# A change to a kernel

A Trainium2 kernel in raw Bass. Each change is traced through the code before it is run; then its result is given, and at the end why.

## The inputs

From the reference program:

~~~python
kernel_name = 'mk_adaln_d1_jaxref_r8_065c93'
~~~

The reference program's inputs, by name, type and shape:

~~~text
L0_attn_hidden_states: float32 [4, 1024, 128]
L0_attn_q_a: float32 [16, 128, 64]
L0_attn_q_b: float32 [16, 64, 8]
L0_attn_k_a: float32 [16, 128, 64]
L0_attn_k_b: float32 [16, 64, 8]
L0_attn_v_w: float32 [128, 128]
L0_attn_v_b: float32 [128]
L0_attn_o_w: float32 [128, 128]
L0_attn_o_b: float32 [128]
L0_ffn_gate_w: float32 [128, 8]
L0_ffn_bias: float32 [8]
L0_ffn_up_w: float32 [8, 128, 512]
L0_ffn_up_b: float32 [8, 512]
L0_ffn_down_w: float32 [8, 512, 128]
L0_ffn_down_b: float32 [8, 128]
L0_ffn_sw_up: float32 [128, 512]
L0_ffn_sb_up: float32 [512]
L0_ffn_sw_down: float32 [512, 128]
L0_ffn_sb_down: float32 [128]
L0_c: float32 [4, 128]
L0_wmod: float32 [128, 768]
~~~

## The kernel

This version passes the check below. Parts that the changes do not touch are left out, as marked.

~~~python
import concourse.bass as bass
from concourse import mybir
# ... lines 3 to 8 stand in the diff
B, T, D, H, R = 4, 1024, 128, 16, 64
HD = D // H
P = 128
TT = T // P
NT = B * TT
CH = 512
NC = B * T // CH
HG = 4
NG = H // HG
# ... lines 18 to 23 stand in the diff
KB = KA + 3
SCALE = float(HD) ** -0.5
# ... lines 26 to 39 left out
NR = len(ROWS)
# ... lines 41 to 44 left out
LEAD = 12
XR = 3
PR = 4
# ... lines 48 to 50 left out
    row_at = NR + LEAD
# ... lines 52 to 119 left out
XBANK = exp_banks()
SLOT_BYTES = 18 * 16
PART_BYTES = 3 * 16
PV_FREE = PR
# ... lines 124 to 129 stand in the diff
            return ctx.enter_context(nc.sbuf_tensor(name, shape, dt))
        def sem(name):
            return ctx.enter_context(nc.semaphore(name))
# ... lines 133 to 140 stand in the diff
        hT = sb("hT", [P, 2, CH])
        qf = sb("qf", [P, 2, CH])
        rest = sb("rest", [P, 2, CH])
        parts = sb("parts", [P, 2, 3, CH], BF16)
        o_sb = sb("o_sb", [P, 2, CH])
# ... lines 146 to 155 left out
        ident = sb("ident", [P, P])
# ... lines 157 to 159 left out
        ones16 = sb("ones16", [16, T], BF16)
        wq = sb("wq", [P, D])
        wk = sb("wk", [P, D])
        wv = sb("wv", [P, D])
        wo = sb("wo", [P, D])
# ... lines 165 to 170 left out
        wm = sb("wm", [P, 6 * D])
        modT = sb("modT", [P, 6, B])
        modc = sb("modc", [P, 2])
        gates = sb("gates", [P, 2, B, D])
        gw = sb("gw", [P, E])
        gb_sb = sb("gb_sb", [1, E])
        ub = sb("ub", [P, NE, IT])
        db_sb = sb("db_sb", [NE, D])
        score = sb("score", [P, NT, E])
        below = sb("below", [P, E, E])
        rank = sb("rank", [P, NT, E])
        wsum = sb("wsum", [P, NT])
        wts = sb("wts", [P, NT, NE])
        st2 = sb("st2", [P, NT, 6])
# ... lines 185 to 190 stand in the diff
        qaT_sb = probs[:, 0:1024].rearrange("p (n d) -> p n d", n=8)
        kaT_sb = probs[:, 1024:2048].rearrange("p (n d) -> p n d", n=8)
        qbd = probs[:, 2048:2176].rearrange("p (n d) -> p n d", n=8)
# ... lines 194 to 211 stand in the diff
        waited_pool = sem("waited_pool")
        waited_dve = sem("waited_dve")
# ... lines 214 to 225 left out
        silu_done = sem("silu_done")
# ... lines 227 to 234 stand in the diff
        var_done = sem("var_done")
# ... lines 236 to 242 left out
        vg_done = sem("vg_done")
# ... lines 244 to 248 left out
        exp_done = sem("exp_done")
        tri_done = sem("tri_done")
        pv_done = sem("pv_done")
        out_copied = sem("out_copied")
        rden_done = sem("rden_done")
        ffn_loaded = sem("ffn_loaded")
        bias_loaded = sem("bias_loaded")
# ... lines 256 to 263 left out
        h2_filled = sem("h2_filled")
# ... lines 265 to 267 left out
        route_step = sem("route_step")
        wts_done = sem("wts_done")
        wt_filled = sem("wt_filled")
# ... lines 271 to 283 stand in the diff
        def batches(eng, body):
# ... lines 285 to 290 stand in the diff
            return NU * (NG * b + q) + PV_FREE
        def exps(b, q, u):
            return NX * (NG * b + q) + sum(COLS_PER_UNIT[:u + 1]) + XR
        @block.sync
        def _(sp):
# ... lines 296 to 304 left out
            sp.dma_start(ob_sb[:, :], o_b).then_inc(small_loaded, 16)
            sp.dma_start(gw[:, :], gate_w).then_inc(small_loaded, 16)
            sp.dma_start(gb_sb[:, :], gate_b).then_inc(small_loaded, 16)
            sp.dma_start(x_sb[:, TT:NT, :], xt[:, TT:NT, :]).then_inc(x_rest, 16)
            sp.dma_start(ub[:, 0:E, :], up_b).then_inc(bias_loaded, 16)
# ... lines 310 to 315 stand in the diff
                    dst = parts_dram[bass.ds(b, 1), side, part, :, :, CH * c:CH * c + CH]
                    sp.dma_start(dst.rearrange("b h d t -> (b h d) t"), parts[:, side, part, :])\
# ... lines 318 to 340 left out
            def body(b, last):
                for s in PLAN[last]:
# ... lines 343 to 351 left out
                    if not last and s == ("exp", 1, 8, 0):
                        for side in range(2):
                            sp.wait_ge(parts_stored[side], 2 * PART_BYTES * (b + 2))
                        sp.wait_ge(exp_filled, NX * (NG * b + 1))
                        load_slot(b + 1, 0)
                if not last:
                    sp.wait_ge(exp_filled, NX * NG * (b + 1))
                    load_slot(b + 1, NG - 1)
# ... lines 360 to 375 stand in the diff
            pool.memset(identb[:, :], 0.0).then_inc(consts_zeroed, 1)
# ... lines 377 to 379 left out
            pool.memset(vg[:, :, :, :, :], 0.0).then_inc(consts_zeroed, 1)
            pool.wait_ge(consts_zeroed, 6)
            for m in (ident, identb):
                pool.affine_select(out=m[:, :], in_=m[:, :], compare_op=ALU.not_equal, fill=1.0, base=0,
                                   pattern=[[-1, P]], channel_multiplier=1).then_inc(consts_made, 1)
            pool.affine_select(out=maskb[:, :], in_=maskb[:, :], compare_op=ALU.is_ge, fill=NEG, base=0,
                               pattern=[[-1, P]], channel_multiplier=1).then_inc(consts_made, 1)
# ... lines 387 to 392 stand in the diff
                pool.tensor_tensor(rstd[:, c, :], rstd[:, c, :], mhalf[:, 0:4], ALU.pow).then_inc(rstd_done, 1)
# ... lines 394 to 437 left out
            def body(b, last):
                for s in PLAN[last]:
                    if s[0] == "exp":
# ... lines 441 to 444 left out
                        if u in DIAG and k == COLS_PER_UNIT[u] - 1:
                            pool.wait_ge(exp_done, exps(b, q, u))
                            pool.sem_inc(waited_pool, 1)
                            pool.affine_select(out=pr4[:, u % PR, :, 0:P], in_=pr4[:, u % PR, :, 0:P],
                                               compare_op=ALU.is_ge, fill=0.0, base=0,
                                               pattern=[[0, HG], [1, P]], channel_multiplier=-1)\
# ... lines 451 to 459 left out
                if not last:
                    pool.wait_ge(turn_free, turn(b, last, ("prep", "v", 1)) + 1)
                    pool.wait_ge(pv_done, units(b, NG - 1))
                    group_v(b + 1, 0)
# ... lines 464 to 469 stand in the diff
            act.dma_start(kaT_sb, kaT).then_inc(lowrank_loaded, 16)
# ... lines 471 to 526 left out
            for c in range(NC):
                b = c // 2
                act.wait_ge(h2_filled, c + 1)
                act.activation(h2T[:, CH * c:CH * c + CH], ps[4 + c % 2][:, :], ACT.Identity,
                               bias=modT[:, 3, b:b + 1], scale=modT[:, 4, b:b + 1]).then_inc(h2_done, 1)
# ... lines 532 to 551 stand in the diff
            pe.wait_ge(lowrank_loaded, 16 * 6)
            for side, (a, bd) in enumerate(((qaT_sb, qbd), (kaT_sb, kbd))):
                for n in range(8):
                    m = mm(ps[0][:, D * side + 16 * n:D * side + 16 * n + 16], a[:, n, :], bd[:, n, :],
                           start=True, stop=True)
            m.then_inc(qk_folded, 1)
# ... lines 558 to 566 stand in the diff
            pe.wait_ge(ones_made, 2)
            pe.wait_ge(ones_stored, 48)
            def prep(b, c, what, t):
# ... lines 570 to 572 left out
                if what == "norm":
                    pe.wait_ge(norm_done, m + 1)
                    for n in range(4):
                        last = tr(turn_bank[:, P * n:P * n + P], xn[:, c, n, :], ident[:, :])
# ... lines 577 to 674 left out
            for c in range(NC):
# ... lines 676 to 678 left out
                for n in range(4):
                    m = tr(ps[4 + c % 2][:, P * n:P * n + P], xn2[:, 4 * c + n, :], ident[:, :])
                m.then_inc(h2_filled, 1)
            for n in range(NT):
                pe.wait_ge(h2_done, n // 4 + 1)
# ... lines 684 to 691 stand in the diff
                for n in range(4):
                    m = tr(ps[c % 2][0:NE, P * n:P * n + P], wts[:, 4 * c + n, :], ident[:, :])
                m.then_inc(wt_filled, 1)
                if c >= 2:
                    pe.wait_ge(acc_started, c - 1)
                pe.wait_ge(wt_copied, c + 1)
                for n in range(4):
                    m = mm(ps[2 + c % 2][:, P * n:P * n + P], wT[:, c % 2, P * n:P * n + P], db_sb[:, :],
# ... lines 700 to 723 stand in the diff
            dve.memset(ones16[:, :], 1.0).then_inc(ones_made, 1)
            dve.memset(ones[:, :], 1.0).then_inc(ones_made, 1)
            def stat(b, c):
                m = 2 * b + c
                for t in range(4):
                    ins = dve.bn_stats(stats[:, c, t, :], x_sb[:, bass.ds(TT * b + 4 * c + t, 1), :].rearrange(
# ... lines 730 to 733 left out
                for t in range(4):
                    ins = dve.bn_aggr(mv[:, c, t, :], stats[:, c, t, :])
# ... lines 736 to 760 left out
            dve.tensor_copy(wq[:, :], ps[0][:, 0:D]).then_inc(qk_copied, 1)
            dve.tensor_copy(wk[:, :], ps[0][:, D:2 * D]).then_inc(qk_copied, 1)
            dve.wait_ge(mod_filled, 1)
            dve.tensor_copy(modT[:, :, :], ps[1][:, 0:6 * B].rearrange("p (j b) -> p j b", j=6)).then_inc(mod_step, 1)
            dve.wait_ge(mod_step, 1)
# ... lines 766 to 771 stand in the diff
                dve.tensor_scalar(sign_flat[:, j], ps[2 + j][:, :], 0.0, 2.0, ALU.is_ge, ALU.mult).then_inc(mod_step, 1)
            dve.wait_ge(mod_step, 4)
            for j in range(2):
                dve.scalar_tensor_tensor(out=gate_flat[:, j], in0=sign_flat[:, j], scalar=-1.0, in1=ps[2 + j][:, :],
                                         op0=ALU.add, op1=ALU.mult).then_inc(mod_step, 1)
# ... lines 777 to 779 left out
            dve.scalar_tensor_tensor(out=gate_flat[:, :], in0=sign_flat[:, :], scalar=-1.0, in1=gate_flat[:, :],
                                     op0=ALU.add, op1=ALU.mult).then_inc(mod_step, 1)
# ... lines 782 to 790 stand in the diff
                i, c0, w, h0, nh = ROWS[f]
                n = NR * (NG * b + q) + f
                dve.wait_ge(row_filled, n + 1)
                dve.tensor_reduce(rowmax[:, q % 2, h0:h0 + nh, i, c0 // CH], row_bank[f % 2][:, 0:w * nh].rearrange(
                    "p (h s) -> p h s", h=nh), AX.X, ALU.max).then_inc(row_free, 1)
# ... lines 796 to 861 left out
            dve.tensor_tensor(equal, equal, below[:, :, :].unsqueeze(1).broadcast_to([P, NT, E, E]), ALU.mult)\
                .then_inc(route_step, 1)
            dve.wait_ge(route_step, 5)
            dve.tensor_tensor(larger, larger, equal, ALU.add).then_inc(route_step, 1)
# ... lines 866 to 925 stand in the diff
# ... lines 926 to 931 left out
    arrays = dict(
# ... lines 933 to 937 left out
        sw_up=a["ffn_sw_up"], sb_up=a["ffn_sb_up"].reshape(IT, P).T, sw_down=a["ffn_sw_down"],
# ... lines 939 to 947 left out
~~~

## The check

Each version is built for the chip and then run in the instruction-level simulator with its race detector on. The run must end, and the outputs must be finite and agree with the reference within bounds. A version can fail by a data race, a semaphore race, a deadlock, NaN or inf, wrong values, a read of memory that it has not written, or a refusal by the build. The simulator fills memory that was never written with NaN and refuses most reads of bytes that still belong to an earlier tile.

## Change 1, to the kernel above

~~~diff
--- before.py
+++ after.py
@@ -3,6 +3,8 @@
 from contextlib import ExitStack
 F32 = mybir.dt.float32
 BF16 = mybir.dt.bfloat16
+U32 = mybir.dt.uint32
+I32 = mybir.dt.int32
 ALU = mybir.AluOpType
 ACT = mybir.ActivationFunctionType
 AX = mybir.AxisListType
@@ -18,6 +20,14 @@
 E, I = 8, 512
 NE = E + 1
 IT = I // P
+F32_ROW = D + 2
+W_COL, DEST_COL = D, D + 1
+SLOTS = 256
+ST = SLOTS // P
+MOST = B * T // SLOTS
+NS = 2 * MOST + E - 1
+NOWHERE = 1 << 20
+SCHUNK = 4
 EPS = 1e-5
 NEG = -1.0e30
 KA = 9 * HD
@@ -124,6 +134,8 @@
 def adaln_block(nc, x, qaT, kaT, qb, kb, vwT, owT, v_b, o_b, cT, wmod, gate_w, gate_b,
                 up_w, up_b, down_w, down_b, sw_up, sb_up, sw_down, sb_down, out):
     parts_dram = nc.dram_tensor("qk_parts", [B, 2, 3, H, HD, T], BF16).ap()
+    routed_dram = nc.dram_tensor("routed_rows", [NS * SLOTS, F32_ROW], F32).ap()
+    result_dram = nc.dram_tensor("routed_results", [2 * B * T, D], F32).ap()
     ctx = ExitStack()
     with ctx:
         def sb(name, shape, dt=F32):
@@ -133,8 +145,7 @@
         x_sb = sb("x_sb", [P, NT, D])
         y_all = sb("y_all", [P, NT, D])
         v_all = sb("v_all", [P, NT, D])
-        QS = sb("QS", [P, NG * HG * T], BF16)
-        KS = sb("KS", [P, NG * HG * T], BF16)
+        QK = sb("QK", [P, 2 * NG * HG * T], BF16)
         probs = sb("probs", [P, PR * HG * CH])
         vg = sb("vg", [P, 2, TT, HG, 32])
         xn = sb("xn", [P, 2, 4, D])
@@ -185,6 +196,17 @@
         mv2 = sb("mv2", [P, NT, 2])
         rs2 = sb("rs2", [P, NT])
         amax = sb("amax", [P, 2, 4])
+        scale_row = sb("scale_row", [P, B, D])
+        empty_row = sb("empty_row", [P, F32_ROW])
+        earlier = sb("earlier", [P, P])
+        tile_start = sb("tile_start", [P, MOST])
+        tile_number = sb("tile_number", [1, NS])
+        expert_tiles = sb("expert_tiles", [P, 3, E])
+        expert_f = sb("expert_f", [1, NS])
+        expert_of = sb("expert_of", [1, NS], I32)
+        row_at = sb("row_at", [P, 2, NT], U32)
+        ubr = sb("ubr", [P, 4, IT])
+        QS, KS = QK[:, 0:NG * HG * T], QK[:, NG * HG * T:2 * NG * HG * T]
         QS4 = QS[:, :].rearrange("p (g h t) -> p g h t", g=NG, h=HG)
         KS4 = KS[:, :].rearrange("p (g h t) -> p g h t", g=NG, h=HG)
         pr4 = probs[:, :].rearrange("p (s h t) -> p s h t", s=PR, h=HG)
@@ -194,18 +216,45 @@
         kbd = probs[:, 2176:2304].rearrange("p (n d) -> p n d", n=8)
         siluB = probs[:, 2304:2304 + B * P].rearrange("p (b m) -> p b m", b=B)
         gsign = probs[:, 2816:2816 + 2 * B * D].rearrange("p (j b d) -> p j b d", j=2, b=B)
-        uw = QS[:, 0:NE * I * 2].bitcast(F32).rearrange("p (e i) -> p e i", e=NE)
-        dw = KS[:, 0:NE * I * 2].bitcast(F32).rearrange("p (e c h) -> p e c h", e=NE, c=IT)
-        spare = QS[:, NE * I * 2:].bitcast(F32)
-        wT = spare[0:NE, 0:2 * CH].rearrange("e (s t) -> e s t", s=2)
-        fin = spare[:, 2 * CH:4 * CH].rearrange("p (s n d) -> p s n d", s=2, n=4)
+        qk = QK[:, :].bitcast(F32)
+        rows_end = NT * 2 * F32_ROW
+        h2rows = qk[:, 0:rows_end].rearrange("p (n r d) -> p n r d", n=NT, r=2)
+        routed = qk[:, 0:2 * NT * D].rearrange("p (r n d) -> p r n d", r=2, n=NT)
+        at = rows_end + E * I
+        uw = qk[:, rows_end:at].rearrange("p (e i) -> p e i", e=E)
+        shared_uw = qk[:, at:at + I]
+        shared_dw = qk[:, at + I:at + 2 * I].rearrange("p (c h) -> p c h", c=IT)
+        at += 2 * I
+        larger = QK[:, 2 * at:2 * at + NT * E * E].rearrange("p (n e f) -> p n e f", n=NT, e=E)
+        equal = QK[:, 2 * at + NT * E * E:2 * at + 2 * NT * E * E].rearrange("p (n e f) -> p n e f", n=NT, e=E)
+        fin = qk[:, at:at + 2 * CH].rearrange("p (s n d) -> p s n d", s=2, n=4)
+        shift_row = wm[:, 0:B * D].rearrange("p (b d) -> p b d", b=B)
+        not_first = wm[:, B * D:B * D + E * NT].rearrange("p (e n) -> p e n", e=E)
+        ones128 = wo
+        by_rank = xn[:, :, :, :].rearrange("p a n d -> p (a n d)").rearrange("p (a n e) -> p a n e", a=4, n=NT)
+        qf_flat = qf[:, :, :].rearrange("p a t -> p (a t)")
+        chosen = qf_flat[:, 0:NT * E].rearrange("p (n e) -> p n e", n=NT)
+        position = qf_flat[:, NT * E:2 * NT * E].rearrange("p (n e) -> p n e", n=NT)
+        totals = qf_flat[:, NT * E:2 * NT * E].rearrange("p (e n) -> p e n", e=E)
+        running = qf_flat[:, 2 * NT * E:3 * NT * E].rearrange("p (e n) -> p e n", e=E)
+        before_tile = qf_flat[:, 3 * NT * E:4 * NT * E].rearrange("p (e n) -> p e n", e=E)
+        picked = wk[:, 0:4 * NT].rearrange("p (a n) -> p a n", a=4)
+        filled = wq[:, 0:E * MOST].rearrange("p (e k) -> p e k", e=E)
+        past = ones16[0:1, 0:2 * NS * E].bitcast(F32).rearrange("p (k e) -> p k e", k=NS)
+        dw = v_all[:, :, :].rearrange("p (e c) h -> p e c h", e=E)
+        wT = rest[0:NE, :, :]
         yT = probs[:, 0:NT * P]
-        xn2 = probs[:, NT * P:2 * NT * P].rearrange("p (n d) -> p n d", n=NT)
-        h2T = v_all[:, :, :].rearrange("p n d -> p (n d)")
+        h2T = probs[:, NT * P:2 * NT * P]
+        xn2 = h2rows[:, :, 0, 0:D]
         acc = y_all
         hact = probs[:, 0:2 * IT * CH].rearrange("p (s c t) -> p s c t", s=2, c=IT)
-        larger = probs[:, 4096:4096 + NT * E * E].rearrange("p (n e f) -> p n e f", n=NT, e=E)
-        equal = probs[:, 6144:6144 + NT * E * E].rearrange("p (n e f) -> p n e f", n=NT, e=E)
+        vg_flat = vg[:, :, :, :, :].rearrange("p s j h d -> p (s j h d)")
+        ur = vg_flat[:, 0:2 * I].rearrange("p (s i) -> p s i", s=2)
+        dr = vg_flat[:, 2 * I:4 * I].rearrange("p (s c h) -> p s c h", s=2, c=IT)
+        slot_rows = parts[:, :, :, :].rearrange("p s a t -> p (s a t)")[:, 0:2 * SCHUNK * ST * F32_ROW].bitcast(F32)\
+            .rearrange("p (s t d) -> p s t d", s=SCHUNK, t=ST)
+        slotT = hT[:, :, 0:SLOTS]
+        slot_out = o_sb[:, :, :].rearrange("p a t -> p (a t)").rearrange("p (s t d) -> p s t d", s=SCHUNK, t=ST)
         ps = [ctx.enter_context(nc.psum_tensor(f"bank{n}", [P, CH], F32)) for n in range(8)]
         row_bank, exp_bank, out_bank, turn_bank = ps[0:2], ps[2:5], ps[5:7], ps[7]
         turn_b16 = turn_bank[0:3 * HG * TT, 0:P // 2].bitcast(BF16)
@@ -227,8 +276,10 @@
         qk_folded = sem("qk_folded")
         qk_copied = sem("qk_copied")
         mod_filled = sem("mod_filled")
+        o_folded = sem("o_folded")
         mod_step = sem("mod_step")
         mod_done = sem("mod_done")
+        modrow_done = sem("modrow_done")
         turn_filled = sem("turn_filled")
         turn_free = sem("turn_free")
         stat_step = sem("stat_step")
@@ -271,13 +322,39 @@
         wt_copied = sem("wt_copied")
         bias_filled = sem("bias_filled")
         acc_started = sem("acc_started")
-        up_filled = sem("up_filled")
-        act_done = sem("act_done")
-        down_filled = sem("down_filled")
-        acc_done = sem("acc_done")
+        prefilled = sem("prefilled")
+        route_consts = sem("route_consts")
+        chosen_ready = sem("chosen_ready")
+        counted = sem("counted")
+        shared_loaded = sem("shared_loaded")
+        totals_done = sem("totals_done")
+        table_done = sem("table_done")
+        positions_done = sem("positions_done")
+        row_weight_done = sem("row_weight_done")
+        dest_made = sem("dest_made")
+        scaled_rows = sem("scaled_rows")
+        h2rows_done = sem("h2rows_done")
+        second_rows = sem("second_rows")
+        rows_sent = sem("rows_sent")
+        shared_up = sem("shared_up")
+        shared_gelu = sem("shared_gelu")
+        shared_down = sem("shared_down")
+        shared_copied = sem("shared_copied")
+        slot_rows_loaded = [sem(f"slot_rows_loaded{k}") for k in range(SCHUNK)]
+        slotT_filled = sem("slotT_filled")
+        slotT_copied = sem("slotT_copied")
+        up_copied = sem("up_copied")
+        down_copied = sem("down_copied")
+        slot_gelu = sem("slot_gelu")
+        slot_up = sem("slot_up")
+        slot_down = sem("slot_down")
+        slot_weighted = sem("slot_weighted")
+        results_sent = [sem(f"results_sent{k}") for k in range(SCHUNK)]
+        results_loaded = [sem(f"results_loaded{c}") for c in range(NC)]
+        rank0_added = sem("rank0_added")
         fin_step = sem("fin_step")
         fin_done = sem("fin_done")
-        stored = sem("stored")
+        stored = [sem(f"stored{cc}") for cc in range(2)]
         block = ctx.enter_context(nc.Block())
         xt = x.rearrange("(n p) d -> p n d", p=P)
         ot = out.rearrange("(n p) d -> p n d", p=P)
@@ -285,6 +362,14 @@
             with eng.Fori(0, B - 1) as b:
                 body(b, False)
             body(B - 1, True)
+        def slot_tiles(eng, step):
+            for k in range(SCHUNK):
+                step(0, k, False)
+            with eng.Fori(1, NS // SCHUNK) as turn_of_ring:
+                for k in range(SCHUNK):
+                    step(turn_of_ring, k, False)
+            for k in range(NS % SCHUNK):
+                step(NS // SCHUNK, k, True)
         def turn(b, last, step):
             return TURN0 + LOOP_TURNS * b + TURN[last][step]
         def units(b, q):
@@ -310,6 +395,9 @@
             sp.dma_start(ub[:, E, :], sb_up).then_inc(bias_loaded, 16)
             sp.dma_start(db_sb[0:E, :], down_b).then_inc(bias_loaded, 16)
             sp.dma_start(db_sb[E:NE, :], sb_down).then_inc(bias_loaded, 16)
+            sp.wait_ge(route_consts, 6)
+            sp.dma_start(routed_dram.rearrange("(n p) d -> p n d", p=P),
+                         empty_row[:, :].unsqueeze(1).broadcast_to([P, NS * ST, F32_ROW])).then_inc(prefilled, 16)
             def store_parts(b, c, side):
                 sp.wait_ge(split_done, 2 * (2 * b + c) + side + 1)
                 for part in range(3):
@@ -360,16 +448,34 @@
             batches(sp, body)
             sp.wait_ge(exp_filled, NX * NG * B)
             sp.wait_ge(row_filled, NR * NG * B)
-            sp.dma_start(uw[:, 0:E, :], up_w).then_inc(ffn_loaded, 16)
-            sp.dma_start(uw[:, E, :], sw_up).then_inc(ffn_loaded, 16)
+            sp.dma_start(shared_uw, sw_up).then_inc(shared_loaded, 16)
+            sp.dma_start(shared_dw, sw_down.rearrange("(c p) h -> p c h", p=P)).then_inc(shared_loaded, 16)
+            sp.dma_start(uw, up_w).then_inc(ffn_loaded, 16)
+            sp.wait_ge(vg_done, NG * B)
             for e in range(E):
                 sp.dma_start(dw[:, e, :, :], down_w[e, :, :].rearrange("(c p) h -> p c h", p=P)).then_inc(ffn_loaded, 16)
-            sp.dma_start(dw[:, E, :, :], sw_down.rearrange("(c p) h -> p c h", p=P)).then_inc(ffn_loaded, 16)
+            sp.wait_ge(rows_sent, 16 * 2 * NT)
+            rd = routed_dram.rearrange("(n t p) d -> p n t d", t=ST, p=P)
+            def load(j, k, peeled):
+                if not isinstance(j, int) or j > 0:
+                    sp.wait_ge(results_sent[k], 16 * ST * j)
+                sp.dma_start(slot_rows[:, k, :, :],
+                             rd[:, bass.ds(SCHUNK * j + k, 1), :, :].rearrange("p n t d -> p (n t) d"))\
+                  .then_inc(slot_rows_loaded[k], 16)
+            slot_tiles(sp, load)
+            for k in range(SCHUNK):
+                sp.wait_ge(results_sent[k], 16 * ST * ((NS + SCHUNK - 1 - k) // SCHUNK))
+            res = result_dram.rearrange("(r n p) d -> p r n d", r=2, p=P)
+            for c in range(NC):
+                for r in range(2):
+                    sp.dma_start(routed[:, r, 4 * c:4 * c + 4, :], res[:, r, 4 * c:4 * c + 4, :])\
+                      .then_inc(results_loaded[c], 16)
             with sp.Fori(0, B) as b:
                 for cc in range(2):
                     sp.wait_ge(fin_done, 2 * b + cc + 1)
-                    sp.dma_start(ot[:, bass.ds(TT * b + 4 * cc, 4), :], fin[:, cc, :, :]).then_inc(stored, 16)
-            sp.wait_ge(stored, 16 * (NC + 1))
+                    sp.dma_start(ot[:, bass.ds(TT * b + 4 * cc, 4), :], fin[:, cc, :, :]).then_inc(stored[cc], 16)
+            for cc in range(2):
+                sp.wait_ge(stored[cc], 16 * B)
         @block.gpsimd
         def _(pool):
             pool.memset(ident[:, :], 0.0).then_inc(consts_zeroed, 1)
@@ -387,6 +493,18 @@
             pool.affine_select(out=below[:, :, :], in_=below[:, :, :], compare_op=ALU.is_gt, fill=0.0, base=0,
                                pattern=[[1, E], [-1, E]], channel_multiplier=0).then_inc(consts_made, 1)
             pool.memset(vg[:, :, :, :, HD:HD + 1], 1.0).then_inc(vg_ready, 1)
+            pool.memset(earlier[:, :], 1.0).then_inc(route_consts, 1)
+            pool.memset(empty_row[:, :], 0.0).then_inc(route_consts, 1)
+            pool.wait_ge(route_consts, 2)
+            pool.iota(empty_row[:, DEST_COL:DEST_COL + 1].bitcast(U32), pattern=[[0, 1]], base=NOWHERE,
+                      channel_multiplier=0).then_inc(route_consts, 1)
+            pool.sem_inc(waited_pool, 1)
+            pool.affine_select(out=earlier[:, :], in_=earlier[:, :], compare_op=ALU.is_gt, fill=0.0, base=0,
+                               pattern=[[1, P]], channel_multiplier=-1).then_inc(route_consts, 1)
+            pool.iota(tile_start[:, :], pattern=[[SLOTS, MOST]], base=0, channel_multiplier=0,
+                      allow_small_or_imprecise_dtypes=True).then_inc(route_consts, 1)
+            pool.iota(tile_number[:, :], pattern=[[1, NS]], base=0, channel_multiplier=0,
+                      allow_small_or_imprecise_dtypes=True).then_inc(route_consts, 1)
             def norm(b, c):
                 m = 2 * b + c
                 pool.wait_ge(var_done, m + 1)
@@ -464,6 +582,47 @@
             batches(pool, body)
             pool.wait_ge(var2_done, 1)
             pool.tensor_tensor(rs2[:, :], rs2[:, :], mhalf[:, :], ALU.pow).then_inc(rs2_done, 1)
+            pool.iota(h2rows[:, :, :, DEST_COL].bitcast(U32), pattern=[[P, NT], [B * T, 2]], base=0,
+                      channel_multiplier=1).then_inc(dest_made, 1)
+            for c in range(NC):
+                pool.wait_ge(h2_filled, c + 1)
+                xc = xn2[:, 4 * c:4 * c + 4, :]
+                for step, (row, op) in enumerate(((1, ALU.mult), (0, ALU.add))):
+                    if step:
+                        pool.wait_ge(scaled_rows, c + 1)
+                    pool.tensor_tensor(xc, xc, (shift_row, scale_row)[row][:, c // 2, :].unsqueeze(1).broadcast_to([P, 4, D]), op)\
+                        .then_inc((scaled_rows, h2rows_done)[step], 1)
+            pool.wait_ge(prefilled, 16)
+            pool.wait_ge(dest_made, 1)
+            pool.wait_ge(positions_done, 1)
+            for r in range(2):
+                for n in range(NT):
+                    if n % 4 == 0:
+                        if r == 0:
+                            pool.wait_ge(h2rows_done, n // 4 + 1)
+                        else:
+                            pool.wait_ge(second_rows, n // 4 + 1)
+                    pool.indirect_dma_start(routed_dram, bass.IndirectOffsetOnAxis(ap=row_at[:, r, n:n + 1], axis=0),
+                                            h2rows[:, n, r, :], None).then_inc(rows_sent, 16)
+            def send(j, k, peeled):
+                pool.wait_ge(slot_weighted, SCHUNK * j + k + 1 + 2)
+                pool.sem_inc(waited_pool, 1)
+                for t in range(ST):
+                    pool.indirect_dma_start(
+                        result_dram, bass.IndirectOffsetOnAxis(ap=slot_rows[:, k, t, DEST_COL:DEST_COL + 1].bitcast(U32),
+                                                               axis=0),
+                        slot_out[:, k, t, :], None, bounds_check=2 * B * T - 1, oob_is_err=False)\
+                        .then_inc(results_sent[k], 16)
+            slot_tiles(pool, send)
+            for m in range(NC + 1):
+                if m < NC:
+                    pool.wait_ge(results_loaded[m], 32)
+                    a = acc[:, 4 * m:4 * m + 4, :]
+                    pool.tensor_tensor(a, a, routed[:, 0, 4 * m:4 * m + 4, :], ALU.add).then_inc(rank0_added, 1)
+                if m >= 1:
+                    pool.wait_ge(fin_step, 6 * m)
+                    pool.tensor_tensor(fin[:, (m - 1) % 2, :, :], fin[:, (m - 1) % 2, :, :],
+                                       x_sb[:, 4 * m - 4:4 * m, :], ALU.add).then_inc(fin_done, 1)
         @block.scalar
         def _(act):
             act.dma_start(qaT_sb, qaT).then_inc(lowrank_loaded, 16)
@@ -532,20 +691,54 @@
             act.wait_ge(gate_filled, 1)
             act.activation(score[:, :, :], ps[6][:, 0:NT * E].rearrange("p (n e) -> p n e", n=NT), ACT.Exp,
                            scale=-1.0).then_inc(gate_exp, 1)
+            act.wait_ge(bias_loaded, 64)
+            def shared(c, first=False, copies=True):
+                par = c % 2 if isinstance(c, int) else c[1]
+                n = c if isinstance(c, int) else c[0]
+                for i in range(IT):
+                    act.wait_ge(shared_up, IT * n + i + 1)
+                    act.wait_ge(shared_down, n + 1)
+                    act.activation(hact[:, par, i, :], ps[i][:, :], ACT.Gelu, bias=ub[:, E, i:i + 1])\
+                        .then_inc(shared_gelu, 1)
+                if not first:
+                    copy_out(n - 1, 1 - par)
+                act.wait_ge(h2rows_done, n + 1)
+                act.activation(h2rows[:, bass.ds(4 * n, 4), 1, 0:D], h2rows[:, bass.ds(4 * n, 4), 0, 0:D], ACT.Copy)\
+                    .then_inc(second_rows, 1)
+            def copy_out(n, par):
+                act.wait_ge(shared_down, n + 1 + 2)
+                act.activation(acc[:, bass.ds(4 * n, 4), :].rearrange("p n d -> p (n d)"), ps[4 + par][:, :], ACT.Copy)\
+                    .then_inc(shared_copied, 1)
+            shared(0, first=True)
+            shared(1)
+            with act.Fori(1, NC // 2) as j:
+                for par in range(2):
+                    shared((2 * j + par, par))
+            copy_out(NC - 1, 1)
             for c in range(NC):
                 act.wait_ge(wt_filled, c + 1)
                 if c >= 2:
                     act.wait_ge(bias_filled, c - 1)
                 act.activation(wT[:, c % 2, :], ps[c % 2][0:NE, :], ACT.Copy).then_inc(wt_copied, 1)
-            act.wait_ge(bias_loaded, 64)
-            with act.Fori(0, B) as b:
-                for n in range(2 * NE):
-                    e = n % NE
-                    act.wait_ge(down_filled, 2 * NE * b + n + 1)
-                    for i in range(IT):
-                        act.wait_ge(up_filled, IT * (2 * NE * b + n) + i + 1)
-                        act.activation(hact[:, n % 2, i, :], ps[i][:, :], ACT.Gelu, bias=ub[:, e, i:i + 1])\
-                            .then_inc(act_done, 1)
+            def take(j, k):
+                act.wait_ge(slotT_filled, SCHUNK * j + k + 1)
+                act.activation(slotT[:, k % 2, :], ps[6 + k % 2][:, 0:SLOTS], ACT.Copy).then_inc(slotT_copied, 1)
+            def gelus(j, k):
+                act.wait_ge(up_copied, SCHUNK * j + k + 1)
+                act.wait_ge(slot_down, SCHUNK * j + k + 1)
+                for m in range(IT):
+                    act.wait_ge(slot_up, IT * (SCHUNK * j + k) + m + 1)
+                    act.activation(hact[:, k % 2, m, 0:SLOTS], ps[m][:, 0:SLOTS], ACT.Gelu,
+                                   bias=ubr[:, k % 4, m:m + 1]).then_inc(slot_gelu, 1)
+            take(0, 0)
+            take(0, 1)
+            gelus(0, 0)
+            def step(j, k, peeled):
+                if not peeled or k + 2 < NS % SCHUNK:
+                    take(j, k + 2)
+                if not peeled or k + 1 < NS % SCHUNK:
+                    gelus(j, k + 1)
+            slot_tiles(act, step)
         @block.tensor
         def _(pe):
             mm, tr = nc.tensor.matmul, nc.tensor.transpose
@@ -558,9 +751,9 @@
             pe.wait_ge(silu_done, 1)
             for j in range(6):
                 mm(ps[1][:, B * j:B * j + B], wm[:, D * j:D * j + D], silu[:, 2, :], start=True, stop=True)
-            for j in range(2):
+            for bank, j in ((2, 2), (3, 5), (4, 3), (5, 4)):
                 for b in range(B):
-                    m = mm(ps[2 + j][:, D * b:D * b + D], siluB[:, b, :], wm[:, D * (3 * j + 2):D * (3 * j + 3)],
+                    m = mm(ps[bank][:, D * b:D * b + D], siluB[:, b, :], wm[:, D * j:D * j + D],
                            start=True, stop=True)
             m.then_inc(mod_filled, 1)
             pe.wait_ge(consts_made, 4)
@@ -684,8 +877,35 @@
                 mm(ps[6][:, E * n:E * n + E], h2T[:, P * n:P * n + P], gw[:, :], start=True, stop=False)
                 m = mm(ps[6][:, E * n:E * n + E], ones[:, :], gb_sb[:, :], start=False, stop=True)
             m.then_inc(gate_filled, 1)
+            pe.wait_ge(shared_loaded, 32)
+            def shared_ups(n, par):
+                for i in range(IT):
+                    pe.wait_ge(shared_gelu, IT * n + i + 1)
+                    mm(ps[i][:, :], shared_uw[:, P * i:P * i + P], h2T[:, bass.ds(CH * n, CH)],
+                       start=True, stop=True).then_inc(shared_up, 1)
+            def shared_downs(n, par):
+                pe.wait_ge(shared_gelu, IT * (n + 2))
+                pe.wait_ge(shared_copied, n + 1)
+                for t in range(4):
+                    for i in range(IT):
+                        m = mm(ps[4 + par][:, P * t:P * t + P], hact[:, par, i, P * t:P * t + P],
+                               shared_dw[:, i, :], start=(i == 0), stop=(i == IT - 1))
+                m.then_inc(shared_down, 1)
+            shared_ups(0, 0)
+            shared_ups(1, 1)
+            shared_downs(0, 0)
+            pe.wait_ge(chosen_ready, 1)
+            picks = chosen[:, :, :].rearrange("p n e -> p (n e)")
+            mm(ps[7][:, 0:NT * E], earlier[:, :], picks, start=True, stop=True)
+            mm(ps[7][:, NT * E:2 * NT * E], ones128[:, :], picks, start=True, stop=True).then_inc(counted, 1)
+            with pe.Fori(1, NC // 2) as j:
+                for par in range(2):
+                    shared_ups(2 * j + par, par)
+                    shared_downs(2 * j + par - 1, 1 - par)
+            shared_downs(NC - 1, 1)
             pe.wait_ge(wts_done, 2)
             pe.wait_ge(bias_loaded, 64)
+            pe.wait_ge(shared_gelu, IT * (NC + 1))
             for c in range(NC):
                 if c >= 2:
                     pe.wait_ge(wt_copied, c - 1)
@@ -700,24 +920,36 @@
                            start=True, stop=True)
                 m.then_inc(bias_filled, 1)
             pe.wait_ge(acc_started, NC)
-            pe.wait_ge(ffn_loaded, 16 * (3 + E))
-            with pe.Fori(0, B) as b:
-                def up(n):
-                    for i in range(IT):
-                        pe.wait_ge(act_done, IT * (2 * NE * b + n) + i + 1)
-                        mm(ps[i][:, :], uw[:, n % NE, P * i:P * i + P], h2T[:, bass.ds(T * b + CH * (n // NE), CH)],
-                           start=True, stop=True).then_inc(up_filled, 1)
-                up(0)
-                for n in range(2 * NE):
-                    if n + 1 < 2 * NE:
-                        up(n + 1)
-                    pe.wait_ge(act_done, IT * (2 * NE * b + n) + IT + IT)
-                    pe.wait_ge(acc_done, 2 * NE * b + n + 1)
-                    for t in range(4):
-                        for i in range(IT):
-                            m = mm(ps[4 + n % 2][:, P * t:P * t + P], hact[:, n % 2, i, P * t:P * t + P],
-                                   dw[:, n % NE, i, :], start=(i == 0), stop=(i == IT - 1))
-                    m.then_inc(down_filled, 1)
+            def turn_rows(j, k):
+                pe.wait_ge(slot_rows_loaded[k % SCHUNK], 16 * (j + k // SCHUNK + 1))
+                pe.wait_ge(slotT_copied, SCHUNK * j + k + 1)
+                for t in range(ST):
+                    m = tr(ps[6 + k % 2][:, P * t:P * t + P], slot_rows[:, k % SCHUNK, t, 0:D], ident[:, :])
+                m.then_inc(slotT_filled, 1)
+            def up(j, k):
+                pe.wait_ge(up_copied, SCHUNK * j + k + 1)
+                pe.wait_ge(slotT_copied, SCHUNK * j + k + 1 + 2)
+                for m in range(IT):
+                    pe.wait_ge(slot_gelu, IT * (SCHUNK * j + k) + m + 1)
+                    mm(ps[m][:, 0:SLOTS], ur[:, k % 2, P * m:P * m + P], slotT[:, k % 2, :],
+                       start=True, stop=True).then_inc(slot_up, 1)
+            turn_rows(0, 0)
+            turn_rows(0, 1)
+            up(0, 0)
+            def step(j, k, peeled):
+                if not peeled or k + 2 < NS % SCHUNK:
+                    turn_rows(j, k + 2)
+                if not peeled or k + 1 < NS % SCHUNK:
+                    up(j, k + 1)
+                pe.wait_ge(slot_gelu, IT * (SCHUNK * j + k + 2))
+                pe.wait_ge(down_copied, SCHUNK * j + k + 1)
+                pe.wait_ge(slot_weighted, SCHUNK * j + k + 1)
+                for t in range(ST):
+                    for m in range(IT):
+                        last = mm(ps[4 + k % 2][:, P * t:P * t + P], hact[:, k % 2, m, P * t:P * t + P],
+                                  dr[:, k % 2, m, :], start=(m == 0), stop=(m == IT - 1))
+                last.then_inc(slot_down, 1)
+            slot_tiles(pe, step)
         @block.vector
         def _(dve):
             dve.memset(probs[:, 2048:2304], 0.0).then_inc(lowrank_zeroed, 1)
@@ -766,6 +998,12 @@
             dve.tensor_scalar(modT[:, 1:5:3, :], modT[:, 1:5:3, :], 1.0, None, ALU.add).then_inc(mod_step, 1)
             dve.wait_ge(mod_step, 2)
             dve.tensor_copy(modc[:, :], modT[:, 0:2, 0:1].rearrange("p j b -> p (j b)")).then_inc(mod_done, 1)
+            dve.tensor_copy(wm[:, 0:B * D], ps[4][:, :]).then_inc(modrow_done, 1)
+            dve.tensor_scalar(scale_row[:, :, :].rearrange("p b d -> p (b d)"), ps[5][:, :], 1.0, None, ALU.add)\
+                .then_inc(modrow_done, 1)
+            dve.memset(not_first[:, :, :], 1.0).then_inc(modrow_done, 1)
+            dve.wait_ge(modrow_done, 3)
+            dve.memset(not_first[:, :, 0:1], 0.0)
             gate_flat = gates[:, :, :, :].rearrange("p j b d -> p j (b d)")
             sign_flat = gsign[:, :, :, :].rearrange("p j b d -> p j (b d)")
             for j in range(2):
@@ -782,9 +1020,12 @@
             dve.wait_ge(mod_step, 8)
             dve.tensor_tensor(wog[:, :, :], gates[:, 0, :, :], wo[:, :].unsqueeze(1).broadcast_to([P, B, D]), ALU.mult)
             dve.tensor_tensor(obg[:, :, :], gates[0:1, 0, :, :], ob_sb[:, :].unsqueeze(1).broadcast_to([1, B, D]),
-                              ALU.mult)
-            for free, count in ((exp_done, XR), (pv_done, PV_FREE), (out_copied, 2), (act_done, IT), (acc_done, 2),
-                                (down_filled, 2), (stored, 16)):
+                              ALU.mult).then_inc(o_folded, 1)
+            dve.wait_ge(o_folded, 1)
+            dve.memset(ones128[:, :], 1.0)
+            for free, count in ((exp_done, XR), (pv_done, PV_FREE), (out_copied, 2), (shared_gelu, IT),
+                                (shared_down, 2), (shared_copied, 1), (slotT_copied, 2), (slot_gelu, IT),
+                                (slot_down, 2), (slot_weighted, 2)):
                 dve.sem_inc(free, count)
             dve.memset(wts[:, :, E:NE], 1.0)
             def row_max(b, q, f):
@@ -866,60 +1107,125 @@
             dve.wait_ge(route_step, 6)
             dve.tensor_reduce(rank[:, :, :], larger, AX.X, ALU.add).then_inc(route_step, 1)
             dve.wait_ge(route_step, 7)
-            dve.scalar_tensor_tensor(out=rank[:, :, :].rearrange("p n e -> p (n e)"),
-                                     in0=rank[:, :, :].rearrange("p n e -> p (n e)"), scalar=1.5,
-                                     in1=score[:, :, :].rearrange("p n e -> p (n e)"),
+            flat = "p n e -> p (n e)"
+            dve.tensor_scalar(chosen[:, :, :], rank[:, :, :], 1.5, None, ALU.is_lt).then_inc(chosen_ready, 1)
+            dve.scalar_tensor_tensor(out=wts[:, :, 0:E], in0=rank[:, :, :], scalar=1.5, in1=score[:, :, :],
                                      op0=ALU.is_lt, op1=ALU.mult).then_inc(route_step, 1)
             dve.wait_ge(route_step, 8)
-            dve.tensor_reduce(wsum[:, :], rank[:, :, :], AX.X, ALU.add).then_inc(route_step, 1)
+            dve.tensor_reduce(wsum[:, :], wts[:, :, 0:E], AX.X, ALU.add).then_inc(route_step, 1)
             dve.wait_ge(route_step, 9)
             dve.tensor_scalar(wsum[:, :], wsum[:, :], 1e-6, None, ALU.add).then_inc(route_step, 1)
             dve.wait_ge(route_step, 10)
             dve.reciprocal(wsum[:, :], wsum[:, :]).then_inc(route_step, 1)
             dve.wait_ge(route_step, 11)
-            dve.tensor_tensor(wts[:, :, 0:E], rank[:, :, :], wsum[:, :].unsqueeze(2).broadcast_to([P, NT, E]), ALU.mult)\
+            dve.tensor_tensor(wts[:, :, 0:E], wts[:, :, 0:E], wsum[:, :].unsqueeze(2).broadcast_to([P, NT, E]), ALU.mult)\
                 .then_inc(wts_done, 2)
+            dve.wait_ge(wts_done, 2)
+            for r in range(2):
+                dve.scalar_tensor_tensor(out=by_rank[:, 2 + r, :, :], in0=rank[:, :, :], scalar=float(r),
+                                         in1=wts[:, :, 0:E], op0=ALU.is_equal, op1=ALU.mult).then_inc(route_step, 1)
+            dve.wait_ge(counted, 1)
+            dve.tensor_copy(totals[:, :, :], ps[7][:, NT * E:2 * NT * E].rearrange("p (n e) -> p e n", n=NT))                .then_inc(totals_done, 1)
+            dve.wait_ge(totals_done, 1)
+            within = ps[7][:, 0:NT * E].rearrange("p (n e) -> p n e", n=NT)
+            dve.tensor_tensor_scan(running[:, :, :].rearrange("p e n -> p (e n)"),
+                                   not_first[:, :, :].rearrange("p e n -> p (e n)"),
+                                   totals[:, :, :].rearrange("p e n -> p (e n)"), 0.0, ALU.mult, ALU.add)\
+                .then_inc(route_step, 1)
+            dve.wait_ge(route_step, 14)
+            dve.tensor_tensor(filled[:, :, :], running[:, :, NT - 1:NT].broadcast_to([P, E, MOST]),
+                              tile_start[:, :].unsqueeze(1).broadcast_to([P, E, MOST]), ALU.is_gt)\
+                .then_inc(route_step, 1)
+            dve.tensor_tensor(before_tile[:, :, :], running[:, :, :], totals[:, :, :], ALU.subtract).then_inc(route_step, 1)
+            dve.wait_ge(route_step, 16)
+            dve.tensor_reduce(expert_tiles[:, 0, :], filled[:, :, :], AX.X, ALU.add).then_inc(route_step, 1)
+            dve.wait_ge(route_step, 17)
+            dve.tensor_tensor_scan(expert_tiles[:, 1, :], ones128[:, 0:E], expert_tiles[:, 0, :], 0.0,
+                                   ALU.mult, ALU.add).then_inc(route_step, 1)
+            dve.wait_ge(route_step, 18)
+            dve.tensor_tensor(expert_tiles[:, 2, :], expert_tiles[:, 1, :], expert_tiles[:, 0, :], ALU.subtract)\
+                .then_inc(route_step, 1)
+            dve.wait_ge(route_step, 19)
+            dve.scalar_tensor_tensor(out=before_tile[:, :, :],
+                                     in0=expert_tiles[:, 2, :].unsqueeze(2).broadcast_to([P, E, NT]),
+                                     scalar=float(SLOTS), in1=before_tile[:, :, :], op0=ALU.mult, op1=ALU.add)\
+                .then_inc(route_step, 1)
+            dve.wait_ge(route_step, 20)
+            dve.tensor_tensor(position[:, :, :], within, before_tile[:, :, :].rearrange("p e n -> p n e"), ALU.add)\
+                .then_inc(route_step, 1)
+            dve.wait_ge(route_step, 21)
+            for r in range(2):
+                dve.scalar_tensor_tensor(out=by_rank[:, r, :, :], in0=rank[:, :, :], scalar=float(r),
+                                         in1=position[:, :, :], op0=ALU.is_equal, op1=ALU.mult).then_inc(route_step, 1)
+            dve.wait_ge(route_step, 23)
+            dve.tensor_reduce(picked[:, :, :], by_rank[:, :, :, :], AX.X, ALU.add).then_inc(route_step, 1)
+            dve.wait_ge(route_step, 24)
+            dve.tensor_copy(h2rows[:, :, :, W_COL], picked[:, 2:4, :].rearrange("p r n -> p n r"))
+            dve.tensor_copy(row_at[:, :, :], picked[:, 0:2, :]).then_inc(positions_done, 1)
+            dve.tensor_tensor(past[:, :, :], tile_number[:, :].unsqueeze(2).broadcast_to([1, NS, E]),
+                              expert_tiles[0:1, 1, :].unsqueeze(1).broadcast_to([1, NS, E]), ALU.is_ge)\
+                .then_inc(route_step, 1)
+            dve.wait_ge(route_step, 25)
+            dve.tensor_reduce(expert_f[:, :], past[:, :, :], AX.X, ALU.add).then_inc(route_step, 1)
+            dve.wait_ge(route_step, 26)
+            dve.tensor_scalar(expert_of[:, :], expert_f[:, :], float(E - 1), None, ALU.min).then_inc(table_done, 1)
+            def copy_up(j, k):
+                e = dve.value_load(expert_of[0:1, bass.ds(SCHUNK * j + k, 1)], min_val=0, max_val=E - 1)
+                dve.tensor_copy(ubr[:, k % 4, :], ub[:, bass.ds(e, 1), :].rearrange("p n d -> p (n d)"))
+                dve.tensor_copy(ur[:, k % 2, :], uw[:, bass.ds(e, 1), :].rearrange("p n d -> p (n d)"))\
+                    .then_inc(up_copied, 1)
+            def copy_down(j, k):
+                e = dve.value_load(expert_of[0:1, bass.ds(SCHUNK * j + k, 1)], min_val=0, max_val=E - 1)
+                dve.tensor_copy(dr[:, k % 2, :, :].rearrange("p c h -> p (c h)"),
+                                dw[:, bass.ds(e, 1), :, :].rearrange("p n c h -> p (n c h)")).then_inc(down_copied, 1)
+            dve.wait_ge(table_done, 1)
+            dve.wait_ge(bias_loaded, 64)
+            dve.wait_ge(ffn_loaded, 16 * (1 + E))
+            copy_up(0, 0)
+            copy_down(0, 0)
+            copy_up(0, 1)
+            copy_down(0, 1)
             for c in range(NC):
                 dve.wait_ge(bias_filled, c + 1)
-                dve.tensor_copy(acc[:, 4 * c:4 * c + 4, :].rearrange("p n d -> p (n d)"), ps[2 + c % 2][:, :])\
-                    .then_inc(acc_started, 1)
-            with dve.Fori(0, B) as b:
-                for n in range(2 * NE):
-                    cc, e = n // NE, n % NE
-                    k = 2 * NE * b + n
-                    dve.wait_ge(down_filled, k + 1 + 2)
-                    dve.wait_ge(acc_done, k + 2)
-                    for t in range(4):
-                        tile = acc[:, bass.ds(TT * b + 4 * cc + t, 1), :].rearrange("p n d -> p (n d)")
-                        w = wts[:, bass.ds(TT * b + 4 * cc + t, 1), e:e + 1].rearrange("p n e -> p (n e)")
-                        ins = dve.scalar_tensor_tensor(out=tile, in0=ps[4 + n % 2][:, P * t:P * t + P], scalar=w,
-                                                       in1=tile, op0=ALU.mult, op1=ALU.add)
-                    ins.then_inc(acc_done, 1)
-                    if e == NE - 1:
-                        dve.wait_ge(acc_done, k + 3)
-                        dve.sem_inc(waited_dve, 1)
-                        m = 2 * b + cc
-                        sums = acc[:, bass.ds(TT * b + 4 * cc, 4), :]
-                        dve.tensor_reduce(amax[:, cc, :], sums, AX.X, ALU.max, apply_absolute_value=True)\
-                            .then_inc(fin_step, 1)
-                        dve.wait_ge(fin_step, 5 * m + 1)
-                        dve.tensor_scalar(amax[:, cc, :], amax[:, cc, :], 0.1, 1e-6, ALU.mult, ALU.add)\
-                            .then_inc(fin_step, 1)
-                        dve.wait_ge(fin_step, 5 * m + 2)
-                        dve.reciprocal(amax[:, cc, :], amax[:, cc, :]).then_inc(fin_step, 1)
-                        dve.wait_ge(fin_step, 5 * m + 3)
-                        dve.tensor_scalar(amax[:, cc, :], amax[:, cc, :], 0.1, None, ALU.mult).then_inc(fin_step, 1)
-                        dve.wait_ge(fin_step, 5 * m + 4)
-                        dve.wait_ge(stored, 16 * (2 * b + 1))
-                        gb = gates[:, 1, bass.ds(b, 1), :].rearrange("p n d -> p (n d)")
-                        for t in range(4):
-                            tile = acc[:, bass.ds(TT * b + 4 * cc + t, 1), :].rearrange("p n d -> p (n d)")
-                            ins = dve.scalar_tensor_tensor(out=fin[:, cc, t, :], in0=tile, scalar=amax[:, cc, t:t + 1],
-                                                           in1=gb, op0=ALU.mult, op1=ALU.mult)
-                        ins.then_inc(fin_step, 1)
-                        dve.wait_ge(fin_step, 5 * m + 5)
-                        dve.tensor_tensor(fin[:, cc, :, :], fin[:, cc, :, :], x_sb[:, bass.ds(TT * b + 4 * cc, 4), :],
-                                          ALU.add).then_inc(fin_done, 1)
+                dve.wait_ge(shared_copied, c + 1 + 1)
+                a = acc[:, 4 * c:4 * c + 4, :].rearrange("p n d -> p (n d)")
+                dve.tensor_tensor(a, ps[2 + c % 2][:, :], a, ALU.add).then_inc(acc_started, 1)
+            dve.wait_ge(slot_up, IT)
+            copy_up(0, 2)
+            def step(j, k, peeled):
+                dve.wait_ge(slot_down, SCHUNK * j + k + 1 + 2)
+                if not isinstance(j, int) or j > 0:
+                    dve.wait_ge(results_sent[k], 16 * ST * j)
+                for t in range(ST):
+                    last = dve.tensor_scalar(slot_out[:, k, t, :], ps[4 + k % 2][:, P * t:P * t + P],
+                                             slot_rows[:, k, t, W_COL:W_COL + 1], None, ALU.mult)
+                last.then_inc(slot_weighted, 1)
+                if not peeled or k + 2 < NS % SCHUNK:
+                    copy_down(j, k + 2)
+                if not peeled or k + 3 < NS % SCHUNK:
+                    copy_up(j, k + 3)
+            slot_tiles(dve, step)
+            for m in range(NC):
+                cc = m % 2
+                sums = acc[:, 4 * m:4 * m + 4, :]
+                dve.wait_ge(rank0_added, m + 1)
+                dve.tensor_tensor(sums, sums, routed[:, 1, 4 * m:4 * m + 4, :], ALU.add).then_inc(fin_step, 1)
+                dve.wait_ge(fin_step, 6 * m + 1)
+                dve.tensor_reduce(amax[:, cc, :], sums, AX.X, ALU.max, apply_absolute_value=True).then_inc(fin_step, 1)
+                dve.wait_ge(fin_step, 6 * m + 2)
+                dve.tensor_scalar(amax[:, cc, :], amax[:, cc, :], 0.1, 1e-6, ALU.mult, ALU.add).then_inc(fin_step, 1)
+                dve.wait_ge(fin_step, 6 * m + 3)
+                dve.reciprocal(amax[:, cc, :], amax[:, cc, :]).then_inc(fin_step, 1)
+                dve.wait_ge(fin_step, 6 * m + 4)
+                dve.tensor_scalar(amax[:, cc, :], amax[:, cc, :], 0.1, None, ALU.mult).then_inc(fin_step, 1)
+                dve.wait_ge(fin_step, 6 * m + 5)
+                if m >= 2:
+                    dve.wait_ge(stored[cc], 16 * (m // 2))
+                for t in range(4):
+                    ins = dve.scalar_tensor_tensor(out=fin[:, cc, t, :], in0=acc[:, 4 * m + t, :],
+                                                   scalar=amax[:, cc, t:t + 1], in1=gates[:, 1, m // 2, :],
+                                                   op0=ALU.mult, op1=ALU.mult)
+                ins.then_inc(fin_step, 1)
 def kernel(**inputs):
     import numpy as np
     import concourse.bacc as bacc
~~~

### Trace

1. Hunks in order.
- Constants: `SLOTS`=256, `ST`=2, `MOST`=16, `NS`=39, `SCHUNK`=4, `F32_ROW`=130.
- DRAM: `routed_rows` [9984,130] and `routed_results` [8192,128].
- SBUF: `QS`/`KS` become views of `QK`. New tiles are `scale_row`, `empty_row`, `earlier`, `row_at`, `ubr` and small tables. Many aliases change: `h2rows`, `routed`, `uw`, `dw`, `h2T`, `ur`, `dr`, `slot_rows`, `slotT`, `slot_out`, `wT`.
- Semaphores: routing, shared-expert and slot families replace `up_filled`/`act_done`/`down_filled`/`acc_done`; `stored` is split in two.
- SP: prefill, weight loads, slot loads, result loads. Pool: constants, row modulation, scatters, final adds.
- ACT and PE: shared expert, then 39 slot tiles; PE also fills banks 4 and 5 with modulation rows and bank 7 with counts.
- DVE: modulation rows, positions, expert table, weight copies, weighting, finish.

2. Layout of `QK`. It has 32768 bf16, so 16384 floats. `rows_end` = 32*2*130 = 8320; `uw` ends at 12416; the shared weights end at 13440. `larger`/`equal` take bf16 26880 to 30976; `fin` takes floats 13440 to 14464. `routed` takes 8192 floats, below `uw`. All fit. `larger` and `fin` overlap, but `larger` dies at route step 7, long before `fin`. The masks hold 0 or 1 in the printed steps, and their sum goes to the fp32 `rank`.

3. Other aliases. `vg` has 2048 floats: `ur` 1024, `dr` 1024. `slot_rows` needs 2080 of the 3072 bf16 in `parts`. `slot_out` needs 1024 of 1024 in `o_sb`. `by_rank` needs 4*32*8 = 1024 of `xn`. `dw` needs 32*128, exactly `v_all`. `past` needs 624 of 1024 in `ones16`. In `qf`, `position` shares 256:512 with `totals`; `totals` is last read by the subtract at route step 16 and `position` is written after the wait for 20. `position` does not touch `chosen`. New tiles add about 4 KiB per partition. The full sum cannot be formed because allocation lines are left out.

4. Is the modulation row safe in banks 4 and 5? PE writes j=3 (shift) to bank 4 and j=4 (scale) to bank 5, all before `mod_filled`. DVE copies bank 4 over `wm[:, 0:512]` after `mod_filled`, so PE has read `wm`. Before PE can reuse these banks for exp or PV work it needs credits, and the `dve.sem_inc(free, count)` loop stands after `dve.wait_ge(modrow_done, 3)`. A `sem_inc` alone would not prove completion, but that wait does. `ones128` overwrites `wo` only after `o_folded`. Any other prologue uses of banks 4 and 5 would be in left-out lines.

5. Pool constants. `route_consts` goes 1, 2 (memsets), wait 2, then 3, 4, 5, 6; SP waits for 6 and prefills. `earlier` keeps j-p>0, so it is an exclusive prefix as lhsT. Pool needs nothing from SP here, so the early SP wait cannot close a cycle.

6. Row modulation. For c=0 Pool waits `h2_filled`>=1, so PE has transposed the old `xn2`. It multiplies by `scale_row`, waits `scaled_rows`, and adds `shift_row`. ACT computes the same scale (index 4) and shift (index 3) into `h2T`. The destination iota gives 128n+4096r+p, which matches `(r n p)`. ACT copies only 0:D into row 1, so columns W and DEST are untouched.

7. Shared expert, with credits gelu 4, down 2, copied 1. `shared_ups(0)` passes on 1..4; `shared_ups(1)` needs 5..8, which free banks 0..3 one at a time. `shared_downs(0)` needs gelu 8 and copied 1. ACT `copy_out(0,0)` needs down 3. In the middle, n=4: gelus need down>=5, so downs 0..2 are done and `hact[0]` is free; PE ran down 2 before ups 4. Last: down 7 needs gelu 36 and copied 8, and `copy_out(7)` needs down 10. No cycle. PE stops at `chosen_ready`, which comes from DVE after ACT's gate exp, issued before `shared(0)`.

8. Does the second count matmul spoil the first in bank 7? Both use start=True. The Trainium skill's PSUM page says this clears written-bits and leaves data, and nothing accumulates afterwards, so both halves stay.

9. Routing counts. `route_step`: by_rank 12,13; scan 14; filled/before 15,16; 17, 18, 19, 20, 21; by_rank 22,23; picked 24; past 25; 26. Each wait matches. `not_first` restarts the running sum at each expert. Tiles needed are at most 8192/256+7 = 39 = `NS`. Position is 256*start + before + within. All values stay below 2^24, so fp32 is exact. `position` has one PSUM input only.

10. Bank 7 is read by DVE as `within`; could `turn_rows(0,1)` overwrite it early? That needs `slot_rows_loaded`, which needs `rows_sent`, which needs `positions_done`, after step 21. It closes. Banks 0..3 are freed by `wt_copied` and `acc_started`, and bank 4/5 copies come before `acc_started` through `shared_copied`.

11. Scatter. Pool waits `prefilled`, `dest_made`, `positions_done`, `h2rows_done` and, for r=1, `second_rows`. SP waits 16*64=1024 before reading. The DMA page warns that only the full count proves data; this wait is for all of it. Empty slots carry 1<<20, above bounds 8191, with `oob_is_err=False`. Each of 8192 result rows has exactly one writer.

12. Slot pipeline, tile t. PE order: turn t+2, up t+1, down t. ACT: take t+2, gelus t+1. DVE step t waits `slot_down`>=t+3, then writes `dr[t%2]` for t+2 and `ur[(t+1)%2]` for t+3. Is `ur` still read by up t+1? PE issues up t+1 before down t, and the tensor-engine page says matmuls complete in program order, so down t covers it. `ubr[(t+3)%4]` was used by gelus t-1, finished. `slotT[t%2]` is rewritten by take t+2 after gelus t, which waited up t. Down t waits `slot_weighted`>=t+1: weights to t-2, freeing its bank.

13. Trips. t=0: up needs `slotT_copied`>=3 and `up_copied`>=1; both come from work that does not wait on PE's slot loop except turn 0. After up 0, `slot_up` 4 releases copy_up 2. Middle, j=5,k=1 (t=21): SP reloads slot 1 only at `results_sent[1]`>=160, five pairs; DVE waits the same before rewriting `slot_out`. Last loop trip, j=8,k=3: turn 37, up 36, copy_down 37, copy_up 38. Peeled k=0: turn 38, up 37, copy_down 38; k=1: up 38. No index reaches 39.

14. Shared semaphores: the two sends of a tile share `results_sent[k]`, but waits are for both and the next pair waits on the previous. SP's final waits are 10,10,10,9 pairs, correct for 39 tiles. `ffn_loaded` waits 144 = one `uw` plus eight `dw`. `dw` over `v_all` waits `vg_done` 16; its increments are in left-out lines.

15. Finish. `routed` replaces `h2rows` after `rows_sent`. Pool adds rank 0, DVE rank 1; six `fin_step` per chunk, and Pool waits 6m for chunk m-1. At m=2 DVE waits `stored[0]`>=16; at m=7, `stored[1]`>=48. SP ends at 64 each. Bias plus shared output started `acc` after `shared_copied`>=c+2, so no term is lost.

16. Weighing. No fault follows from the printed lines. The riskiest new access is copy_up t+3 into `ur` while up t+1 may be reading; `dve.wait_ge(slot_down, SCHUNK * j + k + 1 + 2)` closes it with PE's order. Residual risk is SBUF space and left-out users of banks 4 and 5. The forecast is a pass.

Verdict before the run: it passes the check (chance of passing: 80 in 100).

### Result

The version passed the check.

## Why change 1 passed

A near version failed with a semaphore race:

~~~text
SemaphoreRace: DVE (I-9761) waits for semaphore $216 stored >= 32, which can be met by SP (I-565) (incremented it to 32) and also by SP (I-575) (incremented it to 48): on hardware the wait may pass after either.
~~~

From that version to this one:

~~~diff
--- before.py
+++ after.py
@@ -355,5 +355,5 @@
         fin_step = sem("fin_step")
         fin_done = sem("fin_done")
-        stored = sem("stored")
+        stored = [sem(f"stored{cc}") for cc in range(2)]
         block = ctx.enter_context(nc.Block())
         xt = x.rearrange("(n p) d -> p n d", p=P)
@@ -474,6 +474,7 @@
                 for cc in range(2):
                     sp.wait_ge(fin_done, 2 * b + cc + 1)
-                    sp.dma_start(ot[:, bass.ds(TT * b + 4 * cc, 4), :], fin[:, cc, :, :]).then_inc(stored, 16)
-            sp.wait_ge(stored, 16 * (NC + 1))
+                    sp.dma_start(ot[:, bass.ds(TT * b + 4 * cc, 4), :], fin[:, cc, :, :]).then_inc(stored[cc], 16)
+            for cc in range(2):
+                sp.wait_ge(stored[cc], 16 * B)
         @block.gpsimd
         def _(pool):
@@ -1025,5 +1026,5 @@
             for free, count in ((exp_done, XR), (pv_done, PV_FREE), (out_copied, 2), (shared_gelu, IT),
                                 (shared_down, 2), (shared_copied, 1), (slotT_copied, 2), (slot_gelu, IT),
-                                (slot_down, 2), (slot_weighted, 2), (stored, 16)):
+                                (slot_down, 2), (slot_weighted, 2)):
                 dve.sem_inc(free, count)
             dve.memset(wts[:, :, E:NE], 1.0)
@@ -1220,5 +1221,5 @@
                 dve.wait_ge(fin_step, 6 * m + 5)
                 if m >= 2:
-                    dve.wait_ge(stored, 16 * m)
+                    dve.wait_ge(stored[cc], 16 * (m // 2))
                 for t in range(4):
                     ins = dve.scalar_tensor_tensor(out=fin[:, cc, t, :], in0=acc[:, 4 * m + t, :],
~~~

The easiest break was the guard on reusing `fin[:, cc]`. SP stores chunk 0 and chunk 1 without waiting for the first store, so both may be in flight when DVE reaches m=2 and must know that chunk 0's store has read `fin[:, 0]`.

In the near version both added to one `stored`, which started at 16. The wait for 32 was meant for chunk 0's store. The message says I-565 (to 32) or I-575 (to 48) can meet it; these are likely the stores of chunks 0 and 1.

The passing lines are `.then_inc(stored[cc], 16)` and `dve.wait_ge(stored[cc], 16 * (m // 2))`. At m=2 the wait is for 16 on `stored[0]`, which chunk 1 never touches. Chunk 2's store needs `fin_done` 3, hence `fin_step` 18, hence DVE past that wait. So one store at most is in flight per semaphore at each wait.

The rule comes from the message and from the Trainium skill's DMA page: one semaphore per in-flight slot, because two DMAs sharing one can fill each other's count. The kernel before the change shared `stored` too, but waited for `16 * (2 * b + 1)`: all earlier stores, with none beyond them issued when that count was first awaited. No chip run is shown.

The trace in hindsight. The forecast was right. Step 15 holds the deciding counts, recounted as 16 at m=2, 48 at m=7 and 64 at the end. It did not ask whether the other buffer's store could meet the wait, which is the fault of the near version. Step 14 did ask that for `results_sent`. Step 16 ranked the `ur` rewrite as riskiest; that closure holds, since `slot_down` at t+3 with 2 credits means down t is done, after up t+1. The pass settles the space doubt and, for the simulator, the left-out users of banks 4 and 5. Steps 4 and 14 rested partly on left-out lines.

To carry over. When a double-buffered store's wait moves from "all earlier stores" to "all but the last", check that every increment of the same semaphore that the wait does not count is ordered after the wait or after the increments that it counts. One way is to give each buffer its own semaphore and show that its next store is issued only after the wait.
